# A change to a kernel

A Trainium2 kernel in raw Bass. Each change is traced through the code before it is run; then its result is given, and at the end why.

## The inputs

From the reference program:

~~~python
kernel_name = 'mk_conv_preact_d1_conv_nhwc384_839e98'
_drawn_inputs = setup_inputs
def setup_inputs(seed: int = 0):
    np.random.seed(seed)
    _w = jnp.asarray
    def _rec_inputs():
        import jax
        import jax.numpy as jnp
        _gk = jax.random.key(seed)
        x = -0.000357 + 1 * jax.random.normal(jax.random.fold_in(_gk, 1), (16, 56, 56, 384), jnp.float32)
        return x
    x = _rec_inputs()
    def _L0_conv_setup():
        import jax, jax.numpy as jnp
        import numpy as np
        WS = 7
        HEADS = 12
        HEAD_DIM = 32
        EMBED = 384
        SHIFTED = True
        DISP = WS // 2
        N = WS * WS
        NEG = float('-inf')
        def _shift_masks():
            ul = np.zeros((N, N), np.float32)
            ul[-DISP * WS:, :-DISP * WS] = NEG
            ul[:-DISP * WS, -DISP * WS:] = NEG
            lr = np.zeros((WS, WS, WS, WS), np.float32)
            lr[:, -DISP:, :, :-DISP] = NEG
            lr[:, :-DISP, :, -DISP:] = NEG
            lr = lr.reshape(N, N)
            return (ul, lr)
        def _rel_indices():
            idx = np.array([[x, y] for x in range(WS) for y in range(WS)])
            rel = idx[None, :, :] - idx[:, None, :] + WS - 1
            return rel
        key = jax.random.key(seed)
        k1, k2, k3, k4, k5 = jax.random.split(key, 5)
        B, H, W = (16, 56, 56)
        x = jax.random.normal(k1, (B, H, W, EMBED), jnp.float32)
        w_qkv = jax.random.normal(k2, (3 * HEADS * HEAD_DIM, EMBED), jnp.float32) * 0.02
        pos_emb = jax.random.normal(k3, (2 * WS - 1, 2 * WS - 1), jnp.float32)
        w_out = jax.random.normal(k4, (EMBED, HEADS * HEAD_DIM), jnp.float32) * 0.02
        b_out = jax.random.normal(k5, (EMBED,), jnp.float32) * 0.02
        return {'x': x, 'w_qkv': w_qkv, 'pos_emb': pos_emb, 'w_out': w_out, 'b_out': b_out}
    _L0_conv_all = _L0_conv_setup()
    _L0_conv_in = {k: v for k, v in _L0_conv_all.items() if k in ('w_qkv', 'pos_emb', 'w_out', 'b_out', )}
    del _L0_conv_all
    return {
        "x": x,
        "L0_conv_w_qkv": _L0_conv_in["w_qkv"],
        "L0_conv_pos_emb": _L0_conv_in["pos_emb"],
        "L0_conv_w_out": _L0_conv_in["w_out"],
        "L0_conv_b_out": _L0_conv_in["b_out"],
    }
def setup_inputs(seed=0):
    import zlib
    import numpy as np
    out = dict(_drawn_inputs(seed))
    spreads = {}
    factors = {'L0_conv_b_out': 2.851}
    for name, (base, spread) in spreads.items():
        noise = np.random.default_rng([zlib.crc32(name.encode()), seed]).standard_normal(out[name].shape)
        drawn = base * np.exp(spread * noise) if base else spread * noise
        out[name] = jnp.asarray(drawn.astype(out[name].dtype))
    for name, factor in factors.items():
        out[name] = (out[name] * factor).astype(out[name].dtype)
    return out
~~~

## The kernel

This version passes the check below. Parts that the changes do not touch are left out, as marked.

~~~python
from contextlib import ExitStack
import numpy as np
import concourse.bass as bass
from concourse import mybir
B, H, W, C = 16, 56, 56, 384
WS, HEADS, HD = 7, 12, 32
DISP = WS // 2
N = WS * WS
NW = W // WS
ROWS = B * (H // WS)
PAIRS = NW // 2
PT = 2 * N
RT = NW * N
PAD = 64
KC = C // 128
GROUPS = 32
GC = C // GROUPS
EPS = 1e-5
HH = HEADS // 2
TALL = WS - DISP
BIG = 1e30
SP_, SLABS, ST = 112, 4, 7
HALVES = 2 * SLABS
IMG_ROWS = H // WS
LAST = ROWS // 2 - 1
CONSTS = [("ident", 128), ("perm_in", 2 * PT), ("perm_out", 256), ("flip", 128), ("mask_rows", 512),
# ... lines 27 to 32 left out
CONST_COLS = _at
BIAS_K = 64 + N + 5
# ... lines 35 to 38 left out
def constants():
# ... lines 40 to 43 left out
    for kind in range(2):
# ... lines 45 to 65 left out
    rows = t["mask_rows"].reshape(128, 4, 2, PAD)
# ... lines 67 to 85 left out
    return np.concatenate([t[n] for n, _ in CONSTS], axis=1)
def need(eng, sem, value):
    if isinstance(value, int) and value <= 0:
        return
    eng.wait_ge(sem, value)
FILL = [([("q", 0), ("k", 0)], [("q", 1)]),
        ([("k", 1), ("q", 2)], [("k", 2)]),
        ([("v", 0)], [("v", 1)]),
        ([("v", 2), ("v", 3)], [("x", 0), ("x", 1), ("x", 2)])]
STAT = {6: ("mean", 0), 7: ("var", 0)}
STAT_KINDS = ("mean", "var")
FZ, FZ_VAR = 15, 7
BS_MADE, SC_MADE = 13, 18
BN_AT = [6, 6, 6, 6, 4, 4, 0, 0]
def step_units(k):
    first, second = FILL[k % 4]
    return first + ([STAT[k]] if k in STAT else []), second
UNITS = sum(len(a) + len(b) for a, b in map(step_units, range(8)))
PRO_UNITS = 12 + 2 + 2 + 3 + 13
def unit_at(k, kind, i):
    n = sum(len(a) + len(b) for a, b in map(step_units, range(k)))
    a, b = step_units(k)
    return n + (a + b).index((kind, i))
ROW_FIRST = PRO_UNITS - 13
def v_unit(n, odd, p):
    if isinstance(n, int) and n == 0 and odd == 0:
        return ROW_FIRST + 6 + p
    k = (0 if odd else 4) + (2 if p < 2 else 3)
    return PRO_UNITS + UNITS * (n if odd else n - 1) + unit_at(k, "v", p)
def build(nc, x, w_qkv, pos, w_out, b_out, const, y):
    fp32, f16, bf16, i32 = mybir.dt.float32, mybir.dt.float16, mybir.dt.bfloat16, mybir.dt.int32
    ALU, ACT, AX = mybir.AluOpType, mybir.ActivationFunctionType, mybir.AxisListType
    RMAX = bass.bass_isa.ReduceOp.max
    xt = x.rearrange("b h (e s) c -> b (h e) s c", s=SLABS * ST)
    ctx = ExitStack()
    with ctx:
        def sb(name, shape, dt):
            return ctx.enter_context(nc.sbuf_tensor(name, shape, dt))
        def sem(name):
            return ctx.enter_context(nc.semaphore(name))
        cst = sb("cst", [128, CONST_COLS], fp32)
        def const_of(name, rows=128):
            a, b = CONST_AT[name]
            return cst[0:rows, a:b]
# ... lines 130 to 133 left out
        group = const_of("group").rearrange("p (c g) -> p c g", c=KC)
# ... lines 135 to 164 left out
        dev2 = sb("dev2", [SP_, SLABS, 2, GROUPS], fp32)
        meanb = sb("meanb", [128, GROUPS], fp32)
        varb = sb("varb", [128, GROUPS], fp32)
        root_v = sb("root_v", [128, GROUPS], fp32)
        rs0 = sb("rs0", [128, GROUPS], fp32)
        rs1 = sb("rs1", [128, GROUPS], fp32)
        rs2 = sb("rs2", [128, GROUPS], fp32)
        rs3 = sb("rs3", [128, GROUPS], fp32)
        spread = sb("spread", [128, KC, GROUPS], fp32)
        spread2 = sb("spread2", [128, KC, GROUPS], fp32)
        coef = sb("coef", [128, B + 2, 2 * KC], fp32)
# ... lines 176 to 190 left out
        pf = sb("pf", [128, HEADS, N], fp32)
        ph = sb("ph", [128, HEADS, 2 * PAD], f16)
        pl = sb("pl", [128, HEADS, 2 * PAD], f16)
# ... lines 194 to 197 left out
        ps_sa = ctx.enter_context(nc.psum_tensor("ps_sa", [128, 2, 512], fp32))
        ps_st = ctx.enter_context(nc.psum_tensor("ps_st", [128, 2, 512], fp32))
        ps_pv = ctx.enter_context(nc.psum_tensor("ps_pv", [128, 512], fp32))
        ps_post = ctx.enter_context(nc.psum_tensor("ps_post", [128, 512], fp32))
        ps_pj = [ctx.enter_context(nc.psum_tensor(f"ps_pj{i}", [128, 512], fp32)) for i in range(2)]
# ... lines 203 to 211 left out
        s_slab = sem("slab_loaded")
        s_bn = sem("slab_measured")
        s_fz = sem("statistics_step")
        s_pow = sem("variance_rooted")
        s_reached = sem("sp_waits_met")
        s_coef = sem("coefficients_made")
        s_load = [sem("row_loaded_even"), sem("row_loaded_odd")]
        s_stack = [sem("stacks_filled_even"), sem("stacks_filled_odd")]
        s_store = [sem(f"pair_stored_{i}") for i in range(8)]
# ... lines 221 to 224 left out
        s_xl = sem("x_low_written")
# ... lines 226 to 229 left out
        s_mh = sem("maxima_high")
        s_ml = sem("maxima_low")
        s_dm = sem("shift_tables_made")
        s_st = sem("transposed_scores_in_psum")
        s_ph = sem("probabilities_high")
        s_pl = sem("probabilities_low")
        s_pv = sem("attended_in_psum")
        s_rv = sem("sums_inverted")
        s_av = sem("attended_normalized")
# ... lines 239 to 243 left out
        STACK = 24 * 16
        LOADS = (2 * 3 + 4) * 16
        STORES = [32, 32, 32, 64]
        def unit_count(n, k, kind, i):
            return PRO_UNITS + UNITS * n + unit_at(k, kind, i) + 1
        def hi_index(n, k, kind, i):
            before = 10 + 20 * n + 10 * (k // 4)
            flat = [u for a, b in FILL for u in a + b if u[0] != "x"]
            return before + flat.index((kind, i))
        def x_units(n, k, c):
            return 6 + 6 * n + 3 * (k // 4) + c
        def x_free(n, odd):
            if isinstance(n, int) and n == 0 and not odd:
                return ROW_FIRST + 10
            return unit_count(n if odd else n - 1, 3 if odd else 7, "v", PAIRS - 1)
        def move_row(eng, dram_, tile_of, sems, pair, load, at):
            na, nb = TALL, DISP
            image, row_a, row_b = at
# ... lines 262 to 291 left out
        def _(sp):
# ... lines 293 to 306 left out
            def load_row(n, odd):
                at = rows_of(n, odd)
                for p in range(PAIRS):
                    move_row(sp, x, xs[:, odd, p, :], s_load[odd], p, True, at)
# ... lines 311 to 319 left out
            def reach(sem, value):
                if not (isinstance(value, int) and value <= 0):
                    sp.wait_ge(sem, value)
                    sp.sem_inc(s_reached, 1)
            def stack_row(b, done_units, free):
                reach(s_pjr, done_units)
                reach(s_st, free)
                for part, (qp, kp) in enumerate(((qkh, qkh), (qkl, qkh), (qkh, qkl))):
                    for g in range(4):
                        rows = slice(32 * g, 32 * g + 32)
                        to = slice(32 * part, 32 * part + 32)
                        sp.dma_start(qst[to, b, g, :, :], qp[rows, 0:KC, :]).then_inc(s_stack[b], 16)
                        sp.dma_start(kst[to, b, g, :, :], kp[rows, KC:2 * KC, :]).then_inc(s_stack[b], 16)
            stack_row(0, ROW_FIRST + 6, 0)
            def step(n, first=False, last=False):
                for k in range(8):
                    odd, p, t = k // 4, k % 4, 8 * n + k
                    if p == 1 and not last:
                        reach(s_xb, 8 * n + 4 * odd + 4)
                        reach(s_pj, ROW_FIRST + 13 if first and odd else
                             (ROW_FIRST if first else unit_count(n - 1, 4 * odd + 3, "x", 2)))
                        load_row(n + 1, odd)
                    if p == 2 and not (last and odd):
                        stack_row(1 - odd, unit_count(n, 4 * odd + 1, "k", 2), 8 * n + 4 * odd)
                    if k == 6 and not last:
                        m = n + 2
                        reach(s_bn, SLABS + 2 + n)
                        slab_at = (m & 3) * ST
                        img = ((m >> 2) + 1) & (B - 1)
                        sp.dma_start(sx[:, :, :], xt[img, :, bass.ds(slab_at, ST), :]).then_inc(s_slab, 16)
                    if not (first and k < 3):
                        store(t - 3, n, k - 3)
# ... lines 352 to 366 left out
        def _(pool):
# ... lines 368 to 377 left out
            nc.gpsimd.partition_all_reduce(gmax[:, :], amax[:, :], 128, RMAX).then_inc(s_gmax, 1)
            def x_low(unit, index, slot, b, c, used):
                pool.wait_ge(s_pjr, unit)
                pool.wait_ge(s_xh, index + 1)
                need(pool, s_pj, used)
                nc.gpsimd.tensor_tensor(xl[:, b, c, :, 0:N], xn[:, slot, :, :], xh[:, b, c, :, 0:N],
                                        ALU.subtract).then_inc(s_xl, 1)
            def residual(t, n, j, first=False):
                if j >= 8:
                    n, j = n + 1, j - 8
                pool.wait_ge(s_load[j // 4], LOADS * (n + 1))
                need(pool, s_store[j], STORES[j % 4] * n)
                nc.gpsimd.tensor_tensor(xb[:, j, :], xs[:, j // 4, j % 4, :], bout[:, :], ALU.add).then_inc(s_xb, 1)
            for c in range(KC):
                x_low(ROW_FIRST - KC + c + 1, c, c % 2, 0, c, 0)
            for c in range(KC):
                x_low(PRO_UNITS - KC + c + 1, KC + c, (KC + c) % 2, 1, c, 0)
            pool.wait_ge(s_pjr, 14)
            for j in range(3):
                residual(j, 0, j)
            def step(n, first=False, last=False):
                for k in range(8):
                    t = 8 * n + k
                    if not (last and k + 3 >= 8):
                        residual(t + 3, n, k + 3, first)
                    pool.wait_ge(s_ml, t + 1)
                    need(pool, s_st, t - 1)
                    nc.gpsimd.tensor_tensor(
                        dm[:, k % 2, :, :],
                        const_of("eye").unsqueeze(1).broadcast_to([128, 2 * HEADS, N]),
                        m2[:, k % 2, :, :].rearrange("p a h -> p (a h)").unsqueeze(2).broadcast_to([128, 2 * HEADS, N]),
                        ALU.mult).then_inc(s_dm, 1)
                    if k % 4 == 3 and not last:
                        for c in range(KC):
                            x_low(unit_count(n, k, "x", c), x_units(n, k, c), (k // 4 + c) % 2, k // 4, c,
                                  x_free(n, k // 4))
            step(0, first=True)
            with nc.gpsimd.Fori(1, LAST) as n:
                step(n)
            step(LAST, last=True)
        @block.scalar
        def _(act):
            def high(unit, kind, i, b, p_free, stack_sem, stack_need, bank):
                act.wait_ge(s_pj, unit)
                if kind == "v":
                    need(act, s_pv, p_free)
                    nc.scalar.activation(vh[:, b, i, :, 0:HD], ps_pj[bank][:, 0:C].rearrange("p (h d) -> p h d", h=HEADS),
                                         ACT.Copy).then_inc(s_hi, 1)
                else:
                    need(act, stack_sem, stack_need)
                    nc.scalar.activation(qkh[:, (KC if kind == "k" else 0) + i, :], ps_pj[bank][:, 0:RT],
                                         ACT.Copy).then_inc(s_hi, 1)
            def x_high(unit, slot, b, c, used):
                act.wait_ge(s_pjr, unit)
                need(act, s_pj, used)
                nc.scalar.activation(xh[:, b, c, :, 0:N], xn[:, slot, :, :], ACT.Copy).then_inc(s_xh, 1)
            def root(count):
                act.wait_ge(s_fz, count)
                nc.scalar.activation(root_v[:, :], varb[:, :], ACT.Sqrt).then_inc(s_pow, 1)
            act.wait_ge(s_init, 8)
            root(FZ_VAR)
            for c in range(KC):
                x_high(ROW_FIRST - KC + c + 1, c % 2, 0, c, 0)
            u = ROW_FIRST
            for kind, i in [v for a, b in FILL for v in a + b]:
                if kind == "x":
                    x_high(u + 1, (KC + i) % 2, 1, i, 0)
                else:
                    high(u + 1, kind, i, 0, 0, None, 0, u % 2)
                u += 1
            def units(n, k, part, first, last):
                base = PRO_UNITS + UNITS * n
                odd = k // 4
                for kind, i in step_units(k)[part]:
                    j = unit_at(k, kind, i)
                    if kind in STAT_KINDS:
                        continue
                    if kind == "x":
                        x_high(base + j + 1, (odd + i) % 2, odd, i, x_free(n, odd))
                    else:
                        high(base + j + 1, kind, i, 1 - odd, 8 * n + 4 * odd - 4 + i + 1,
                             s_stack[odd], STACK * (n + 1), j % 2)
            def step(n, first=False, last=False):
                for k in range(8):
                    t = 8 * n + k
                    if not (first and k < 3):
                        attended_high(t - 3)
                    if not (last and k >= 4):
                        units(n, k, 0, first, last)
                    if not (first and k < 1):
                        probabilities(t - 1)
                    if not (last and (k >= 4 or k == 3)):
                        units(n, k, 1, first, last)
                    if k == 7 and not last:
                        root(FZ * (n + 1) + FZ_VAR)
            def attended_high(t):
                act.wait_ge(s_at, t + 1)
                need(act, s_out, t)
                nc.scalar.activation(ath[:, :, :], at_out[:, :, 0:PT], ACT.Copy).then_inc(s_ah, 1)
            def probabilities(t):
                act.wait_ge(s_st, t + 1)
                need(act, s_pl, t)
                nc.scalar.activation(pf[:, :, :].rearrange("p (a h) n -> p a (h n)", a=2), ps_st[:, :, 0:HH * N], ACT.Exp,
                                     scale=sc[:, 0:1])
                need(act, s_pv, t)
                for w in range(2):
                    rows = slice(w * PAD, (w + 1) * PAD)
                    e = nc.scalar.activation(
                        ph[rows, :, w * PAD:w * PAD + N].rearrange("p (a h) n -> p a h n", a=2),
                        ps_st[rows, :, 0:HH * N].rearrange("p a (h n) -> p a h n", h=HH), ACT.Exp, scale=sc[rows, 0:1])
                e.then_inc(s_ph, 1)
            act.wait_ge(s_pre, SC_MADE)
            step(0, first=True)
            with nc.scalar.Fori(1, LAST) as n:
# ... lines 492 to 499 left out
        def _(dve):
# ... lines 501 to 558 left out
            def measure(slab_slot, groups, done):
                for g in groups:
                    last = nc.vector.bn_stats(st6[:, slab_slot, g, :], sx[:, :, g * GC:(g + 1) * GC])
                if done:
                    last.then_inc(s_bn, 1)
            def stat_sums():
                nc.vector.tensor_reduce(red1[:, :], st6[:, :, :, 1:5:3].rearrange("p s g e -> p g s e"), AX.XY,
                                        ALU.add).then_inc(s_fz, 1)
                nc.vector.tensor_reduce(red2[:, :], st6[:, :, :, 2:6:3].rearrange("p s g e -> p g s e"), AX.XY,
                                        ALU.add).then_inc(s_fz, 1)
            def stat_mean(unit, bank, base):
                dve.wait_ge(s_pj, unit)
                nc.vector.tensor_copy(meanb[:, :], ps_pj[bank][:, 0:GROUPS]).then_inc(s_pjr, 1)
                dve.wait_ge(s_pjr, unit)
                nc.vector.tensor_tensor(dev[:, :, :, :], st6[:, :, :, 1:5:3].rearrange("p s g e -> p s e g"),
                                        meanb[0:SP_, :].unsqueeze(1).unsqueeze(1).broadcast_to([SP_, SLABS, 2, GROUPS]),
                                        ALU.subtract).then_inc(s_fz, 1)
                dve.wait_ge(s_fz, base + 3)
                nc.vector.tensor_tensor(dev2[:, :, :, :], dev[:, :, :, :], dev[:, :, :, :], ALU.mult).then_inc(s_fz, 1)
                dve.wait_ge(s_fz, base + 4)
                nc.vector.tensor_reduce(red3[:, :], dev2[:, :, :, :].rearrange("p s e g -> p g (s e)"), AX.X,
                                        ALU.add).then_inc(s_fz, 1)
                dve.wait_ge(s_fz, base + 5)
                nc.vector.scalar_tensor_tensor(red4[:, :], red2[:, :], 2.0 / (ST * GC), red3[:, :], ALU.mult,
                                               ALU.add).then_inc(s_fz, 1)
            def stat_var(unit, bank):
                dve.wait_ge(s_pj, unit)
                nc.vector.tensor_scalar(varb[:, :], ps_pj[bank][:, 0:GROUPS], EPS, None, ALU.add).then_inc(s_pjr, 1)
                dve.wait_ge(s_pjr, unit)
                nc.vector.tensor_copy(rs2[:, :], varb[:, :]).then_inc(s_fz, 1)
            def stat_coef(slot, base, roots):
                dve.wait_ge(s_pow, roots)
                nc.vector.reciprocal(rs0[:, :], root_v[:, :]).then_inc(s_fz, 1)
                nc.vector.tensor_tensor(spread[:, :, :], group, meanb[:, :].unsqueeze(1).broadcast_to([128, KC, GROUPS]),
                                        ALU.mult).then_inc(s_fz, 1)
                dve.wait_ge(s_fz, base + 8)
                nc.vector.tensor_tensor(rs1[:, :], rs0[:, :], rs0[:, :], ALU.mult).then_inc(s_fz, 1)
                dve.wait_ge(s_fz, base + 9)
                nc.vector.tensor_reduce(coef[:, slot, 0:KC], spread[:, :, :], AX.X, ALU.add).then_inc(s_fz, 1)
                dve.wait_ge(s_fz, base + 10)
                nc.vector.tensor_tensor(rs2[:, :], rs1[:, :], varb[:, :], ALU.mult).then_inc(s_fz, 1)
                dve.wait_ge(s_fz, base + 12)
                nc.vector.tensor_scalar(rs1[:, :], rs2[:, :], -0.5, 1.5, ALU.mult, ALU.add).then_inc(s_fz, 1)
                dve.wait_ge(s_fz, base + 13)
                nc.vector.tensor_tensor(rs3[:, :], rs1[:, :], rs0[:, :], ALU.mult).then_inc(s_fz, 1)
                dve.wait_ge(s_fz, base + 14)
                nc.vector.tensor_tensor(spread2[:, :, :], group, rs3[:, :].unsqueeze(1).broadcast_to([128, KC, GROUPS]),
                                        ALU.mult).then_inc(s_fz, 1)
                dve.wait_ge(s_fz, base + 15)
                nc.vector.tensor_reduce(coef[:, slot, KC:2 * KC], spread2[:, :, :], AX.X, ALU.add).then_inc(s_coef, 1)
            for s in range(SLABS):
                dve.wait_ge(s_slab, 16 * (s + 1))
                measure(s, range(GROUPS), True)
            dve.wait_ge(s_bn, SLABS)
            stat_sums()
            stat_mean(u + 1, u % 2, 0)
            stat_var(u + 2, (u + 1) % 2)
            stat_coef(0, 0, 1)
            u += 2
            dve.wait_ge(s_slab, 16 * (SLABS + 1))
            measure(0, range(GROUPS), True)
            dve.wait_ge(s_coef, 1)
            def x_norm(unit, bank, index, slot, img, c):
                dve.wait_ge(s_pj, unit)
                need(dve, s_xh, index - 1)
                need(dve, s_xl, index - 1)
                nc.vector.tensor_scalar(xn[:, slot, :, :].rearrange("p w n -> p (w n)"), ps_pj[bank][:, 0:RT],
                                        coef[:, img, c:c + 1], coef[:, img, KC + c:KC + c + 1],
                                        ALU.subtract, ALU.mult).then_inc(s_pjr, 1)
            def low(bank, hi, kind, i, b, p_free, stack_sem, stack_need):
                dve.wait_ge(s_hi, hi)
                if kind == "v":
                    need(dve, s_pv, p_free)
                    nc.vector.tensor_tensor(vl[:, b, i, :, :], ps_pj[bank][:, 0:C].rearrange("p (h d) -> p h d", h=HEADS),
                                            vh[:, b, i, :, 0:HD], ALU.subtract).then_inc(s_pjr, 1)
                else:
                    need(dve, stack_sem, stack_need)
                    a = (KC if kind == "k" else 0) + i
                    nc.vector.tensor_tensor(qkl[:, a, :], ps_pj[bank][:, 0:RT], qkh[:, a, :], ALU.subtract).then_inc(s_pjr, 1)
            for c in range(KC):
                x_norm(u + 1, u % 2, c, c % 2, 0, c)
                u += 1
            h = 0
            for kind, i in [v for a, b in FILL for v in a + b]:
                if kind == "x":
                    x_norm(u + 1, u % 2, KC + i, (KC + i) % 2, 0, i)
                else:
# ... lines 646 to 649 left out
            def units(n, k, part, first):
                base, odd = PRO_UNITS + UNITS * n, k // 4
                for kind, i in step_units(k)[part]:
                    j = unit_at(k, kind, i)
                    if kind == "x":
                        if i == 0:
                            dve.wait_ge(s_coef, n + 1)
                        x_norm(base + j + 1, j % 2, x_units(n, k, i), (odd + i) % 2, (n + 1) >> 2, i)
                    elif kind == "mean":
                        stat_mean(base + j + 1, j % 2, FZ * (n + 1))
                    elif kind == "var":
                        stat_var(base + j + 1, j % 2)
                    else:
                        low(j % 2, hi_index(n, k, kind, i) + 1, kind, i, 1 - odd,
                            8 * n + 4 * odd - 4 + i + 1, s_stack[odd], STACK * (n + 1))
            def logits(t, n, k):
                dve.wait_ge(s_sa, t + 1)
                bias = bc[:, bias_kind(n, k // 4, k % 4), :]
                nc.vector.tensor_tensor(lg[:, :, :, :], ps_sa[:, :, 0:HH * N].rearrange("p a (h n) -> p a h n", h=HH),
                                        bias.unsqueeze(1).unsqueeze(1).broadcast_to([128, 2, HH, N]),
                                        ALU.add).then_inc(s_lg, 1)
            def attended_low(t):
                dve.wait_ge(s_ah, t + 1)
                need(dve, s_out, t)
                nc.vector.tensor_tensor(atl[:, :, :], at_out[:, :, 0:PT], ath[:, :, :], ALU.subtract).then_inc(s_al, 1)
            def maxima(t, k):
                dve.wait_ge(s_lg, t + 1)
                nc.vector.tensor_reduce(mx[:, k % 2, :], lg[:, :, :, :].rearrange("p a h n -> p (a h) n"), AX.X,
                                        ALU.max).then_inc(s_mx, 1)
            def maxima_high(t, k):
                dve.wait_ge(s_mx, t + 1)
                need(dve, s_dm, t - 1)
                nc.vector.tensor_copy(m2[:, k % 2, 0, :], mx[:, k % 2, :]).then_inc(s_mh, 1)
            def maxima_low(t, k):
                dve.wait_ge(s_mh, t + 1)
                nc.vector.tensor_tensor(m2[:, k % 2, 1, :], mx[:, k % 2, :], m2[:, k % 2, 0, :], ALU.subtract).then_inc(s_ml, 1)
            def invert(t):
                dve.wait_ge(s_pv, t + 1)
                nc.vector.reciprocal(rv[:, :], pv_out[:, :, HD]).then_inc(s_rv, 1)
            def normalize(t):
                dve.wait_ge(s_rv, t + 1)
                need(dve, s_at, t)
                nc.vector.tensor_tensor(av[:, :, :], pv_out[:, :, 0:HD], rv[:, :].unsqueeze(2).broadcast_to([128, HEADS, HD]),
                                        ALU.mult).then_inc(s_av, 1)
            def output(t, j):
                dve.wait_ge(s_out, t + 1)
                dve.wait_ge(s_xb, t + 1)
                nc.vector.scalar_tensor_tensor(xb[:, j % 8, :], ps_post[0:PT, 0:C], sc[0:PT, 2:3], xb[:, j % 8, :],
                                               ALU.mult, ALU.add).then_inc(s_fin, 1)
            def split_probabilities(t):
                dve.wait_ge(s_ph, t + 1)
                need(dve, s_pv, t)
                for w in range(2):
                    rows, cols = slice(w * PAD, (w + 1) * PAD), slice(w * PAD, w * PAD + N)
                    e = nc.vector.tensor_tensor(pl[rows, :, cols], pf[rows, :, :], ph[rows, :, cols], ALU.subtract)
                e.then_inc(s_pl, 1)
            def step(n, first=False, last=False):
                at = 0
                for k in range(8):
                    t = 8 * n + k
                    logits(t, n, k)
                    if not (first and k < 3):
                        attended_low(t - 3)
                    maxima(t, k)
                    if not last and k == 0:
                        dve.wait_ge(s_slab, 16 * (SLABS + 2 + n))
                    if not last and BN_AT[k]:
                        measure((n + 1) & 3, range(at, at + BN_AT[k]), at + BN_AT[k] == GROUPS)
                        at += BN_AT[k]
                    maxima_high(t, k)
                    if not last and k == 6:
                        dve.wait_ge(s_bn, SLABS + 2 + n)
                        stat_sums()
                    if not (last and k >= 4):
                        units(n, k, 0, first)
                    maxima_low(t, k)
                    if not (first and k < 2):
                        invert(t - 2)
                        normalize(t - 2)
                    if not (first and k < 3):
                        output(t - 3, k - 3)
                    if not (first and k < 1):
                        split_probabilities(t - 1)
                    if not (last and (k >= 4 or k == 3)):
                        units(n, k, 1, first)
                    if not last and k == 7:
                        stat_coef(((n + 1) >> 2) + 1, FZ * (n + 1), n + 2)
            step(0, first=True)
            with nc.vector.Fori(1, LAST) as n:
                step(n)
# ... lines 740 to 753 left out
        def _(pe):
            mm = nc.tensor.matmul
            def bank_free(unit):
                need(pe, s_pjr, unit - 2)
# ... lines 758 to 775 left out
            def stat_unit(kind, unit, bank, fz):
                bank_free(unit)
                pe.wait_ge(s_fz, fz)
                mm(ps_pj[bank][:, 0:GROUPS], const_of("mean_of", SP_), (red1 if kind == "mean" else red4)[:, :],
                   start=True, stop=True).then_inc(s_pj, 1)
# ... lines 781 to 783 left out
            def x_unit(unit, bank, b, c, loaded):
                bank_free(unit)
                pe.wait_ge(s_load[b], loaded)
                for p in range(PAIRS):
                    m = nc.tensor.transpose(ps_pj[bank][:, p * PT:(p + 1) * PT], xs[:, b, p, c * 128:(c + 1) * 128],
                                            perm_in[:, 1 if p == PAIRS - 1 else 0, :])
                m.then_inc(s_pj, 1)
            def project_unit(unit, bank, kind, i, b, x_ready):
                bank_free(unit)
                pe.wait_ge(s_xh, x_ready)
                pe.wait_ge(s_xl, x_ready)
                for c in range(KC):
                    for n_, (xa, wa) in enumerate(((xh, wh), (xh, wl), (xl, wh))):
# ... lines 797 to 805 left out
            for c in range(KC):
                x_unit(u + 1, u % 2, 0, c, LOADS)
                u += 1
            for kind, i in [v for a, b in FILL for v in a + b]:
                if kind == "x":
                    x_unit(u + 1, u % 2, 1, i, LOADS)
                else:
                    project_unit(u + 1, u % 2, kind, i, 0, KC)
                u += 1
            def units(n, k, part, first):
                base, odd = PRO_UNITS + UNITS * n, k // 4
                for kind, i in step_units(k)[part]:
                    j = unit_at(k, kind, i)
                    if kind == "x":
                        x_unit(base + j + 1, j % 2, odd, i, LOADS * (n + 2))
                    elif kind in STAT_KINDS:
                        stat_unit(kind, base + j + 1, j % 2, FZ * (n + 1) + (2 if kind == "mean" else 6))
                    else:
                        project_unit(base + j + 1, j % 2, kind, i, 1 - odd, 6 * n + 6 + 3 * odd)
# ... lines 825 to 841 left out
            def transposed_scores(t, n, k):
                odd, p = k // 4, k % 4
                pe.wait_ge(s_dm, t + 1)
                need(pe, s_ph, t)
                kind = bias_kind(n, odd, p)
# ... lines 847 to 855 left out
                m.then_inc(s_st, 1)
            def attend(t, n, k):
                odd, p = k // 4, k % 4
                pe.wait_ge(s_pl, t + 1)
                pe.wait_ge(s_pjr, v_unit(n, odd, p) + 1)
                need(pe, s_av, t)
                for h in range(HEADS):
                    mm(pv_out[:, h, :], ph[:, h, :], vh[:, odd, p, h, :], start=True, stop=False, skip_group_check=True)
                    mm(pv_out[:, h, 0:HD], ph[:, h, :], vl[:, odd, p, h, :], start=False, stop=False, skip_group_check=True)
                    m = mm(pv_out[:, h, :], pl[:, h, :], vh[:, odd, p, h, :], start=False, stop=True, skip_group_check=True)
                m.then_inc(s_pv, 1)
            def transpose_attended(t, k):
                pe.wait_ge(s_av, t + 1)
                need(pe, s_fin, t)
                for c in range(KC):
                    m = nc.tensor.transpose(at_out[:, c, :],
                                            av[:, 4 * c:4 * c + 4, :].rearrange("p h d -> p (h d)"),
                                            perm_out[:, 1 if k % 4 == PAIRS - 1 else 0, :])
                m.then_inc(s_at, 1)
            def project_out(t):
                pe.wait_ge(s_al, t + 1)
                for c in range(KC):
                    for n_, (a, w) in enumerate(((ath, woh), (ath, wol), (atl, woh))):
                        m = mm(ps_post[0:PT, 0:C], a[:, c, :], w[:, c, :], start=c == 0 and n_ == 0,
                               stop=c == KC - 1 and n_ == 2)
                m.then_inc(s_out, 1)
            def back(n, k, lag):
                return (n, k - lag) if k >= lag else (n - 1, k - lag + 8)
            def step(n, first=False, last=False):
                for k in range(8):
                    t = 8 * n + k
                    scores(t, n, k)
                    if not (first and k < 3):
                        transpose_attended(t - 3, k - 3 + 8)
                    if not (last and k >= 4):
                        units(n, k, 0, first)
                    if not (first and k < 2):
                        attend(t - 2, *back(n, k, 2))
                    if not (first and k < 1):
                        transposed_scores(t - 1, *back(n, k, 1))
                    if not (first and k < 3):
                        project_out(t - 3)
                    if not (last and (k >= 4 or k == 3)):
                        units(n, k, 1, first)
            pe.wait_ge(s_init, 8)
            pe.wait_ge(s_zero, 1)
            pe.wait_ge(s_bias, 6)
            step(0, first=True)
            with nc.tensor.Fori(1, LAST) as n:
# ... lines 905 to 916 left out
def kernel(x, L0_conv_w_qkv, L0_conv_pos_emb, L0_conv_w_out, L0_conv_b_out):
# ... lines 918 to 923 left out
    args = [nc.dram_tensor(k, a.shape, mybir.dt.from_np(a.dtype), kind="ExternalInput").ap() for k, a in arrays.items()]
    out = nc.dram_tensor("out", (B, H, W, C), mybir.dt.float32, kind="ExternalOutput").ap()
# ... lines 926 to 929 left out
~~~

## The check

Each version is built for the chip and then run in the instruction-level simulator with its race detector on. The run must end, and the outputs must be finite and agree with the reference within bounds. A version can fail by a data race, a semaphore race, a deadlock, NaN or inf, wrong values, a read of memory that it has not written, or a refusal by the build. The simulator fills memory that was never written with NaN and refuses most reads of bytes that still belong to an earlier tile.

## Change 1, to the kernel above

~~~diff
--- before.py
+++ after.py
@@ -90,13 +90,14 @@
     eng.wait_ge(sem, value)
 FILL = [([("q", 0), ("k", 0)], [("q", 1)]),
         ([("k", 1), ("q", 2)], [("k", 2)]),
-        ([("v", 0)], [("v", 1)]),
-        ([("v", 2), ("v", 3)], [("x", 0), ("x", 1), ("x", 2)])]
-STAT = {6: ("mean", 0), 7: ("var", 0)}
+        ([("v", 0)], [("x", 0), ("v", 1)]),
+        ([("x", 1), ("v", 2), ("x", 2)], [("v", 3)])]
+ROW_UNITS = [u for a, b in FILL for u in a + b]
+STAT = {5: ("mean", 0), 6: ("var", 0)}
 STAT_KINDS = ("mean", "var")
-FZ, FZ_VAR = 15, 7
+FZ, FZ_VAR = 22, 7
 BS_MADE, SC_MADE = 13, 18
-BN_AT = [6, 6, 6, 6, 4, 4, 0, 0]
+BN_AT = [7, 7, 6, 6, 6, 0, 0, 0]
 def step_units(k):
     first, second = FILL[k % 4]
     return first + ([STAT[k]] if k in STAT else []), second
@@ -109,7 +110,7 @@
 ROW_FIRST = PRO_UNITS - 13
 def v_unit(n, odd, p):
     if isinstance(n, int) and n == 0 and odd == 0:
-        return ROW_FIRST + 6 + p
+        return ROW_FIRST + ROW_UNITS.index(("v", p))
     k = (0 if odd else 4) + (2 if p < 2 else 3)
     return PRO_UNITS + UNITS * (n if odd else n - 1) + unit_at(k, "v", p)
 def build(nc, x, w_qkv, pos, w_out, b_out, const, y):
@@ -165,11 +166,9 @@
         dev2 = sb("dev2", [SP_, SLABS, 2, GROUPS], fp32)
         meanb = sb("meanb", [128, GROUPS], fp32)
         varb = sb("varb", [128, GROUPS], fp32)
-        root_v = sb("root_v", [128, GROUPS], fp32)
         rs0 = sb("rs0", [128, GROUPS], fp32)
         rs1 = sb("rs1", [128, GROUPS], fp32)
         rs2 = sb("rs2", [128, GROUPS], fp32)
-        rs3 = sb("rs3", [128, GROUPS], fp32)
         spread = sb("spread", [128, KC, GROUPS], fp32)
         spread2 = sb("spread2", [128, KC, GROUPS], fp32)
         coef = sb("coef", [128, B + 2, 2 * KC], fp32)
@@ -212,9 +211,7 @@
         s_slab = sem("slab_loaded")
         s_bn = sem("slab_measured")
         s_fz = sem("statistics_step")
-        s_pow = sem("variance_rooted")
         s_reached = sem("sp_waits_met")
-        s_coef = sem("coefficients_made")
         s_load = [sem("row_loaded_even"), sem("row_loaded_odd")]
         s_stack = [sem("stacks_filled_even"), sem("stacks_filled_odd")]
         s_store = [sem(f"pair_stored_{i}") for i in range(8)]
@@ -232,7 +229,7 @@
         s_dm = sem("shift_tables_made")
         s_st = sem("transposed_scores_in_psum")
         s_ph = sem("probabilities_high")
-        s_pl = sem("probabilities_low")
+        s_pl = [sem("probabilities_low_first"), sem("probabilities_low_second")]
         s_pv = sem("attended_in_psum")
         s_rv = sem("sums_inverted")
         s_av = sem("attended_normalized")
@@ -248,13 +245,12 @@
             return PRO_UNITS + UNITS * n + unit_at(k, kind, i) + 1
         def hi_index(n, k, kind, i):
             before = 10 + 20 * n + 10 * (k // 4)
-            flat = [u for a, b in FILL for u in a + b if u[0] != "x"]
-            return before + flat.index((kind, i))
+            return before + [u for u in ROW_UNITS if u[0] != "x"].index((kind, i))
         def x_units(n, k, c):
             return 6 + 6 * n + 3 * (k // 4) + c
         def x_free(n, odd):
             if isinstance(n, int) and n == 0 and not odd:
-                return ROW_FIRST + 10
+                return ROW_FIRST + ROW_UNITS.index(("v", PAIRS - 1)) + 1
             return unit_count(n if odd else n - 1, 3 if odd else 7, "v", PAIRS - 1)
         def move_row(eng, dram_, tile_of, sems, pair, load, at):
             na, nb = TALL, DISP
@@ -341,7 +337,7 @@
                         load_row(n + 1, odd)
                     if p == 2 and not (last and odd):
                         stack_row(1 - odd, unit_count(n, 4 * odd + 1, "k", 2), 8 * n + 4 * odd)
-                    if k == 6 and not last:
+                    if k == 5 and not last:
                         m = n + 2
                         reach(s_bn, SLABS + 2 + n)
                         slab_at = (m & 3) * ST
@@ -391,13 +387,20 @@
             for c in range(KC):
                 x_low(ROW_FIRST - KC + c + 1, c, c % 2, 0, c, 0)
             for c in range(KC):
-                x_low(PRO_UNITS - KC + c + 1, KC + c, (KC + c) % 2, 1, c, 0)
+                x_low(ROW_FIRST + ROW_UNITS.index(("x", c)) + 1, KC + c, (KC + c) % 2, 1, c, 0)
             pool.wait_ge(s_pjr, 14)
             for j in range(3):
                 residual(j, 0, j)
+            def split_probabilities(t):
+                pool.wait_ge(s_ph, t + 1)
+                need(pool, s_pv, t)
+                nc.gpsimd.tensor_tensor(pl[PAD:, :, PAD:PAD + N], pf[PAD:, :, :], ph[PAD:, :, PAD:PAD + N],
+                                        ALU.subtract).then_inc(s_pl[1], 1)
             def step(n, first=False, last=False):
                 for k in range(8):
                     t = 8 * n + k
+                    if not (first and k < 2):
+                        split_probabilities(t - 2)
                     if not (last and k + 3 >= 8):
                         residual(t + 3, n, k + 3, first)
                     pool.wait_ge(s_ml, t + 1)
@@ -407,14 +410,16 @@
                         const_of("eye").unsqueeze(1).broadcast_to([128, 2 * HEADS, N]),
                         m2[:, k % 2, :, :].rearrange("p a h -> p (a h)").unsqueeze(2).broadcast_to([128, 2 * HEADS, N]),
                         ALU.mult).then_inc(s_dm, 1)
-                    if k % 4 == 3 and not last:
-                        for c in range(KC):
+                    for kind, c in step_units(k)[0] + step_units(k)[1]:
+                        if kind == "x" and not (last and k >= 4):
                             x_low(unit_count(n, k, "x", c), x_units(n, k, c), (k // 4 + c) % 2, k // 4, c,
                                   x_free(n, k // 4))
             step(0, first=True)
             with nc.gpsimd.Fori(1, LAST) as n:
                 step(n)
             step(LAST, last=True)
+            split_probabilities(8 * (LAST + 1) - 2)
+            split_probabilities(8 * (LAST + 1) - 1)
         @block.scalar
         def _(act):
             def high(unit, kind, i, b, p_free, stack_sem, stack_need, bank):
@@ -431,15 +436,11 @@
                 act.wait_ge(s_pjr, unit)
                 need(act, s_pj, used)
                 nc.scalar.activation(xh[:, b, c, :, 0:N], xn[:, slot, :, :], ACT.Copy).then_inc(s_xh, 1)
-            def root(count):
-                act.wait_ge(s_fz, count)
-                nc.scalar.activation(root_v[:, :], varb[:, :], ACT.Sqrt).then_inc(s_pow, 1)
             act.wait_ge(s_init, 8)
-            root(FZ_VAR)
             for c in range(KC):
                 x_high(ROW_FIRST - KC + c + 1, c % 2, 0, c, 0)
             u = ROW_FIRST
-            for kind, i in [v for a, b in FILL for v in a + b]:
+            for kind, i in ROW_UNITS:
                 if kind == "x":
                     x_high(u + 1, (KC + i) % 2, 1, i, 0)
                 else:
@@ -466,17 +467,16 @@
                         units(n, k, 0, first, last)
                     if not (first and k < 1):
                         probabilities(t - 1)
-                    if not (last and (k >= 4 or k == 3)):
+                    if not (last and k >= 4):
                         units(n, k, 1, first, last)
-                    if k == 7 and not last:
-                        root(FZ * (n + 1) + FZ_VAR)
             def attended_high(t):
                 act.wait_ge(s_at, t + 1)
                 need(act, s_out, t)
                 nc.scalar.activation(ath[:, :, :], at_out[:, :, 0:PT], ACT.Copy).then_inc(s_ah, 1)
             def probabilities(t):
                 act.wait_ge(s_st, t + 1)
-                need(act, s_pl, t)
+                for w in range(2):
+                    need(act, s_pl[w], t)
                 nc.scalar.activation(pf[:, :, :].rearrange("p (a h) n -> p a (h n)", a=2), ps_st[:, :, 0:HH * N], ACT.Exp,
                                      scale=sc[:, 0:1])
                 need(act, s_pv, t)
@@ -586,26 +586,33 @@
                 nc.vector.tensor_scalar(varb[:, :], ps_pj[bank][:, 0:GROUPS], EPS, None, ALU.add).then_inc(s_pjr, 1)
                 dve.wait_ge(s_pjr, unit)
                 nc.vector.tensor_copy(rs2[:, :], varb[:, :]).then_inc(s_fz, 1)
-            def stat_coef(slot, base, roots):
-                dve.wait_ge(s_pow, roots)
-                nc.vector.reciprocal(rs0[:, :], root_v[:, :]).then_inc(s_fz, 1)
-                nc.vector.tensor_tensor(spread[:, :, :], group, meanb[:, :].unsqueeze(1).broadcast_to([128, KC, GROUPS]),
-                                        ALU.mult).then_inc(s_fz, 1)
-                dve.wait_ge(s_fz, base + 8)
-                nc.vector.tensor_tensor(rs1[:, :], rs0[:, :], rs0[:, :], ALU.mult).then_inc(s_fz, 1)
-                dve.wait_ge(s_fz, base + 9)
-                nc.vector.tensor_reduce(coef[:, slot, 0:KC], spread[:, :, :], AX.X, ALU.add).then_inc(s_fz, 1)
-                dve.wait_ge(s_fz, base + 10)
-                nc.vector.tensor_tensor(rs2[:, :], rs1[:, :], varb[:, :], ALU.mult).then_inc(s_fz, 1)
-                dve.wait_ge(s_fz, base + 12)
-                nc.vector.tensor_scalar(rs1[:, :], rs2[:, :], -0.5, 1.5, ALU.mult, ALU.add).then_inc(s_fz, 1)
-                dve.wait_ge(s_fz, base + 13)
-                nc.vector.tensor_tensor(rs3[:, :], rs1[:, :], rs0[:, :], ALU.mult).then_inc(s_fz, 1)
-                dve.wait_ge(s_fz, base + 14)
-                nc.vector.tensor_tensor(spread2[:, :, :], group, rs3[:, :].unsqueeze(1).broadcast_to([128, KC, GROUPS]),
-                                        ALU.mult).then_inc(s_fz, 1)
-                dve.wait_ge(s_fz, base + 15)
-                nc.vector.tensor_reduce(coef[:, slot, KC:2 * KC], spread2[:, :, :], AX.X, ALU.add).then_inc(s_coef, 1)
+            def stat_coef(slot, base, i):
+                v, y = varb[:, :], rs0[:, :]
+                if i == 0:
+                    ins = nc.vector.tensor_scalar(rs1[:, :].bitcast(i32), v.bitcast(i32), 1, None, ALU.logical_shift_right)
+                elif i == 1:
+                    ins = nc.vector.tensor_scalar(y.bitcast(i32), rs1[:, :].bitcast(i32), -1.0, float(0x5F3759DF),
+                                                  ALU.mult, ALU.add)
+                elif i < 11 and i % 3 == 2:
+                    ins = nc.vector.scalar_tensor_tensor(rs1[:, :], y, -0.5, v, ALU.mult, ALU.mult)
+                elif i < 11 and i % 3 == 0:
+                    ins = nc.vector.tensor_tensor(rs2[:, :], rs1[:, :], y, ALU.mult)
+                elif i < 11:
+                    ins = nc.vector.scalar_tensor_tensor(y, rs2[:, :], 1.5, y, ALU.add, ALU.mult)
+                elif i == 11:
+                    ins = nc.vector.tensor_tensor(spread[:, :, :], group, meanb[:, :].unsqueeze(1).broadcast_to(
+                        [128, KC, GROUPS]), ALU.mult)
+                elif i == 12:
+                    ins = nc.vector.tensor_tensor(spread2[:, :, :], group, y.unsqueeze(1).broadcast_to(
+                        [128, KC, GROUPS]), ALU.mult)
+                elif i == 13:
+                    ins = nc.vector.tensor_reduce(coef[:, slot, 0:KC], spread[:, :, :], AX.X, ALU.add)
+                else:
+                    ins = nc.vector.tensor_reduce(coef[:, slot, KC:2 * KC], spread2[:, :, :], AX.X, ALU.add)
+                ins.then_inc(s_fz, 1)
+            def stat_step(slot, base, i):
+                dve.wait_ge(s_fz, base + FZ_VAR + i)
+                stat_coef(slot, base, i)
             for s in range(SLABS):
                 dve.wait_ge(s_slab, 16 * (s + 1))
                 measure(s, range(GROUPS), True)
@@ -613,11 +620,12 @@
             stat_sums()
             stat_mean(u + 1, u % 2, 0)
             stat_var(u + 2, (u + 1) % 2)
-            stat_coef(0, 0, 1)
+            for i in range(15):
+                stat_step(0, 0, i)
             u += 2
             dve.wait_ge(s_slab, 16 * (SLABS + 1))
             measure(0, range(GROUPS), True)
-            dve.wait_ge(s_coef, 1)
+            dve.wait_ge(s_fz, FZ)
             def x_norm(unit, bank, index, slot, img, c):
                 dve.wait_ge(s_pj, unit)
                 need(dve, s_xh, index - 1)
@@ -639,7 +647,7 @@
                 x_norm(u + 1, u % 2, c, c % 2, 0, c)
                 u += 1
             h = 0
-            for kind, i in [v for a, b in FILL for v in a + b]:
+            for kind, i in ROW_UNITS:
                 if kind == "x":
                     x_norm(u + 1, u % 2, KC + i, (KC + i) % 2, 0, i)
                 else:
@@ -653,7 +661,7 @@
                     j = unit_at(k, kind, i)
                     if kind == "x":
                         if i == 0:
-                            dve.wait_ge(s_coef, n + 1)
+                            dve.wait_ge(s_fz, FZ * (n + 1))
                         x_norm(base + j + 1, j % 2, x_units(n, k, i), (odd + i) % 2, (n + 1) >> 2, i)
                     elif kind == "mean":
                         stat_mean(base + j + 1, j % 2, FZ * (n + 1))
@@ -699,41 +707,52 @@
             def split_probabilities(t):
                 dve.wait_ge(s_ph, t + 1)
                 need(dve, s_pv, t)
-                for w in range(2):
-                    rows, cols = slice(w * PAD, (w + 1) * PAD), slice(w * PAD, w * PAD + N)
-                    e = nc.vector.tensor_tensor(pl[rows, :, cols], pf[rows, :, :], ph[rows, :, cols], ALU.subtract)
-                e.then_inc(s_pl, 1)
+                nc.vector.tensor_tensor(pl[0:PAD, :, 0:N], pf[0:PAD, :, :], ph[0:PAD, :, 0:N],
+                                        ALU.subtract).then_inc(s_pl[0], 1)
             def step(n, first=False, last=False):
-                at = 0
+                measured = 0
                 for k in range(8):
                     t = 8 * n + k
+                    def between(i):
+                        i += 10 * (k - 6) - 5
+                        if not last and 0 <= i < 15:
+                            stat_step(((n + 1) >> 2) + 1, FZ * (n + 1), i)
                     logits(t, n, k)
+                    between(0)
                     if not (first and k < 3):
                         attended_low(t - 3)
+                    between(1)
                     maxima(t, k)
+                    between(2)
                     if not last and k == 0:
                         dve.wait_ge(s_slab, 16 * (SLABS + 2 + n))
                     if not last and BN_AT[k]:
-                        measure((n + 1) & 3, range(at, at + BN_AT[k]), at + BN_AT[k] == GROUPS)
-                        at += BN_AT[k]
-                    maxima_high(t, k)
-                    if not last and k == 6:
+                        measure((n + 1) & 3, range(measured, measured + BN_AT[k]), measured + BN_AT[k] == GROUPS)
+                        measured += BN_AT[k]
+                    if not last and k == 5:
                         dve.wait_ge(s_bn, SLABS + 2 + n)
                         stat_sums()
+                    maxima_high(t, k)
+                    between(3)
                     if not (last and k >= 4):
                         units(n, k, 0, first)
+                    between(4)
                     maxima_low(t, k)
                     if not (first and k < 2):
                         invert(t - 2)
+                    between(5)
+                    if not (first and k < 2):
                         normalize(t - 2)
+                    between(6)
                     if not (first and k < 3):
                         output(t - 3, k - 3)
+                    between(7)
                     if not (first and k < 1):
                         split_probabilities(t - 1)
-                    if not (last and (k >= 4 or k == 3)):
+                    between(8)
+                    if not (last and k >= 4):
                         units(n, k, 1, first)
-                    if not last and k == 7:
-                        stat_coef(((n + 1) >> 2) + 1, FZ * (n + 1), n + 2)
+                    between(9)
             step(0, first=True)
             with nc.vector.Fori(1, LAST) as n:
                 step(n)
@@ -806,18 +825,18 @@
             for c in range(KC):
                 x_unit(u + 1, u % 2, 0, c, LOADS)
                 u += 1
-            for kind, i in [v for a, b in FILL for v in a + b]:
+            for kind, i in ROW_UNITS:
                 if kind == "x":
                     x_unit(u + 1, u % 2, 1, i, LOADS)
                 else:
                     project_unit(u + 1, u % 2, kind, i, 0, KC)
                 u += 1
-            def units(n, k, part, first):
+            def units(n, k, part, last):
                 base, odd = PRO_UNITS + UNITS * n, k // 4
                 for kind, i in step_units(k)[part]:
                     j = unit_at(k, kind, i)
                     if kind == "x":
-                        x_unit(base + j + 1, j % 2, odd, i, LOADS * (n + 2))
+                        x_unit(base + j + 1, j % 2, odd, i, LOADS * (n + (1 if last else 2)))
                     elif kind in STAT_KINDS:
                         stat_unit(kind, base + j + 1, j % 2, FZ * (n + 1) + (2 if kind == "mean" else 6))
                     else:
@@ -856,7 +875,8 @@
                 m.then_inc(s_st, 1)
             def attend(t, n, k):
                 odd, p = k // 4, k % 4
-                pe.wait_ge(s_pl, t + 1)
+                for w in range(2):
+                    pe.wait_ge(s_pl[w], t + 1)
                 pe.wait_ge(s_pjr, v_unit(n, odd, p) + 1)
                 need(pe, s_av, t)
                 for h in range(HEADS):
@@ -888,15 +908,15 @@
                     if not (first and k < 3):
                         transpose_attended(t - 3, k - 3 + 8)
                     if not (last and k >= 4):
-                        units(n, k, 0, first)
+                        units(n, k, 0, last)
                     if not (first and k < 2):
                         attend(t - 2, *back(n, k, 2))
                     if not (first and k < 1):
                         transposed_scores(t - 1, *back(n, k, 1))
                     if not (first and k < 3):
                         project_out(t - 3)
-                    if not (last and (k >= 4 or k == 3)):
-                        units(n, k, 1, first)
+                    if not (last and k >= 4):
+                        units(n, k, 1, last)
             pe.wait_ge(s_init, 8)
             pe.wait_ge(s_zero, 1)
             pe.wait_ge(s_bias, 6)
~~~

### Trace

1. Hunks, in order.
- `FILL`, `ROW_UNITS`: order q0 k0 q1 k1 q2 k2 v0 x0 v1 x1 v2 x2 v3. `STAT` moves to k=5, 6. `FZ`=22. `BN_AT` ends at k=4.
- `v_unit`, `hi_index`, `x_free`: indices come from `ROW_UNITS`.
- Removed: `root_v`, `rs3`, `s_pow`, `s_coef`. `s_pl` becomes a pair.
- SP: the slab load into `sx` moves to k=5.
- Pool: new `split_probabilities` on partitions 64:128 of `pf`, `ph`, `pl`; `x_low` follows the unit order; two tail splits.
- ACT: `root` is removed; both `s_pl` are waited on; part 1 of k=3 runs in the last step.
- DVE: 15 `stat_step`s on `rs0..rs2`, `spread`, `spread2`, `coef`; waits on `s_fz`; the split covers rows 0:64.
- PE: `units` takes `last`; `attend` waits on both `s_pl`.

2. Unit numbers. `ROW_FIRST`=19, `PRO_UNITS`=32, `UNITS`=28. Both base terms are even, so bank `j % 2` keeps alternating. `v_unit` looks for v0, v1 in k=2 or 6 and for v2, v3 in k=3 or 7, where `FILL` has them. `("x", 2)` is in k=3 and `("k", 2)` in k=1, so SP's `unit_count` calls resolve. The first six units are q and k, matching `ROW_FIRST + 6`. `x_free(0,0)` = 19+12+1 = 32, which is v3, the last prologue reader of buffer 0.

3. `s_fz` count. Sums give 2, mean 4, var 1, coefficient steps 15, for a total of 22 = `FZ`. `between`: k=5 gives i−15<0. k=6 gives steps 0..4 at `between(5..9)`, after `stat_var` in part 0. k=7 gives steps 5..14. Step i waits `base+7+i`, which is every earlier increment, so each same-engine read follows a completion. PE waits base+2 (mean, k=5), and `stat_sums` now precedes it with only `scores(t)` and `transpose_attended` upstream. Removed waits were `s_pow` and `s_coef`. `s_fz >= FZ*(n+1)` at x0 replaces the `s_coef` wait there, and in trip 63 it asks 1408 = 22 + 63·22, which is reached. Only DVE increments `s_fz`.

4. Can `meanb`, `varb`, `rs2` be overwritten under a reader? Step 11 reads `meanb` at k=7 of trip n. The next write is at k=5 of n+1, after `dve.wait_ge(s_fz, FZ * (n + 1))` at k=2 of that trip has seen all 22. The same wait covers `varb` and the `rs2` copy at k=6. `rs1` is first written at step 0 and `rs0` at step 1, before any read.

5. `coef`. Trip n writes slot ((n+1)>>2)+1 and reads slot (n+1)>>2, so they never coincide. Slot 1 is last written at n=2 and first read at n=3, behind the wait for 88. The last trip now reads slot 16, written at n=59..62 and inside 18 slots.

6. Arithmetic. The shift is exact in raw-bit mode, as the Trainium skill's "DVE: scalar operands, raw-bit mode, write accounting and state across instructions" states. Step 1 computes in fp32, so values near 1.06e9 are rounded by about 64 to 128 units, a relative 1e-5 on a seed that is already 3% off. The result is below 2^31. Steps 2..10 form y·(1.5 − 0.5·v·y²) three times: error 3.4e-2, 1.8e-3, 5e-6, then fp32 level. `varb` is a sum of squares plus EPS, so it is positive. Whether the builder takes the integer immediate `1` and int32 views with float scalars, the Trainium skill does not say; this stays a small open risk.

7. x units ahead of v units: does writing `xh`/`xl` hit a buffer in use? At k=2, 3 x writes buffer 0 while projections read buffer 1. Buffer 0 was last read by v3 at k=7 of n−1, and `x_free` gives that unit to both `x_high` and `x_low`. At k=6, 7 the wait is v3 of k=3. In the prologue, x writes buffer 1 and projections read buffer 0 after count 3. For `xn`, index 6+6n+3·odd+c has parity odd+c, equal to the slot. x2 needs `s_xh`, `s_xl` ≥ index−1, which is x0's count, and x0's `x_low` stands in pool step k=2.

8. `xs`. PE's x0 at k=2 waits `LOADS*(n+2)`. SP issues that load at k=1 after `s_xb >= 8n+4`, made in pool step 8n, and after the previous x2, still the last x unit. Neither depends on PE step k=2. In the last trip no load follows, and `LOADS*64` was reached by the load of trip 62; those x results are unused.

9. Pool split. The operands are SBUF only, all starting at partition 64. Reads of `pf`, `ph` follow `pool.wait_ge(s_ph, t + 1)`; the `pf` activation precedes the incrementing one on ACT's FIFO queue. ACT's rewrite waits on both `s_pl[w] >= t`. The `pl` write follows `need(pool, s_pv, t)`, and `attend` waits on both halves. DVE and pool touch disjoint partitions. The initial zeroing of `pl` is left out; if it is behind `s_zero`, PE's wait on it precedes `s_st` and hence `s_ph`.

10. Is there a cycle through pool? Trip 0:
- Pool step 2 does split(0), needing `s_ph` 1 from ACT step 1.
- PE step 2 runs attend(0), then transposed_scores(1), which needs dm(1) from pool step 1.
- ACT probabilities(1) needs `s_pl[1]` ≥ 1, now given. DVE does split(1), then x0's `x_norm`.
- Pool finishes step 2 with dm(2) and `x_low` x0, then split(1) with `s_ph` 2 and `s_pv` 1.
- DVE step 3 runs x1, v2, x2 needing only x0's low, then `maxima_low(3)`, which releases dm(3) and the lows of x1, x2.
- PE step 4 needs `s_xl` ≥ 9, given by those lows, which need nothing from step 4.

k=6, 7 repeat this with the var unit added. v3's `p_free` is 8n at k=3, met by attend(8n−1) in PE step 8n+1. Every wait points backward.

11. Tail. In-loop pool splits end at t=509, and the two added ones are 510 and 511, so `s_pl[1]` reaches 512. probabilities(511) needs 511, from split(510), which needs `s_ph` 511 and `s_pv` 510. In the last trip PE, ACT, DVE and pool all run units for k<4, so `s_pj`, `s_pjr`, `s_xh`, `s_xl` stay in step, and v3 is produced.

12. Slab. `BN_AT` sums to 32 at k=4, which raises `s_bn` to 6+n. SP's `reach(s_bn, SLABS + 2 + n)` guards the `sx` load at k=5, and DVE waits the same count before `stat_sums`. The next `measure` into `st6` comes after step waits that cover the sums and `dev`. The tails of the ACT, DVE, PE and SP blocks and `store` are left out.

13. Weighing. No printed line shows a race, a cycle or a wrong count. The riskiest new access is pool's use of `pf`/`ph`/`pl` rows 64:128, closed by `pool.wait_ge(s_ph, t + 1)`, `need(pool, s_pv, t)` and `need(act, s_pl[w], t)`. What remains is a possible build refusal of the int32 steps. The version is expected to pass.

Verdict before the run: it passes the check (chance of passing: 77 in 100).

### Result

The version failed with a data race.

~~~text
RaceCondition: Serialization hazard (Pool instruction with Q7 core 4 reading SBUF partitions 64-79 then Pool instruction with Q7 core 0 reading SBUF partitions 64-79): the earlier instruction is Pool instruction #28 and engine Pool is only synchronized with Pool instructions through #26 when the current instruction issues; two Q7 cores both reading, or both writing, the same 16 SBUF partitions at the same time can corrupt data and hang the Pool engine (seen on trn2 hardware). Make the Pool engine wait for the earlier instruction's completion before it issues the current one.
Earlier instruction:
I-866 :  PL TensorTensor wait:S[maxima_low]>=2 out=[dt.bfloat16@dm_set+1176:[[2352, 128], [1, 1176]]] in=[dt.float32@cst_set+1467:[[1996, 128], [0, 24], [1, 49]], dt.bfloat16@m2_set+24:[[48, 128], [1, 24], [0, 49]]] op=AluOpType.mult  update:S[shift_tables_made]++1
Current instruction:
I-868 :  PL TensorTensor wait:S[probabilities_high]>=1 out=[dt.float16@pl_set+98368:[[1536, 64], [128, 12], [1, 49]]] in=[dt.float32@pf_set+37632:[[588, 64], [1, 588]], dt.float16@ph_set+98368:[[1536, 64], [128, 12], [1, 49]]] op=AluOpType.subtract  update:S[probabilities_low_second]++1
~~~

## Trying a fix

The message pairs the `dm` multiply of pool step k=1 (instruction #28, `maxima_low` >= 2, 128 partitions from 0, so Q7 core 4 has 64-79) with split(0) at k=2 (`probabilities_high` >= 1). The change's `pl[PAD:, ...]`, `pf[PAD:, ...]` and `ph[PAD:, ...]` start at partition 64, so cores are counted from there and core 0 takes 64-79. Pool is synchronized only through #26. A following full-width Pool instruction meets the mirror hazard. Step 9 noted the start at 64 but not its core mapping. A repair can supply either completion waits on both sides of every split or one core mapping throughout. Exchanging the halves gives the mapping: Pool takes 0:64 from partition 0, cores 0-3, and DVE takes 64:128. The two tail splits call the same function.

~~~diff
--- before.py
+++ after.py
@@ -395,6 +395,6 @@
                 pool.wait_ge(s_ph, t + 1)
                 need(pool, s_pv, t)
-                nc.gpsimd.tensor_tensor(pl[PAD:, :, PAD:PAD + N], pf[PAD:, :, :], ph[PAD:, :, PAD:PAD + N],
-                                        ALU.subtract).then_inc(s_pl[1], 1)
+                nc.gpsimd.tensor_tensor(pl[0:PAD, :, 0:N], pf[0:PAD, :, :], ph[0:PAD, :, 0:N],
+                                        ALU.subtract).then_inc(s_pl[0], 1)
             def step(n, first=False, last=False):
                 for k in range(8):
@@ -708,6 +708,6 @@
                 dve.wait_ge(s_ph, t + 1)
                 need(dve, s_pv, t)
-                nc.vector.tensor_tensor(pl[0:PAD, :, 0:N], pf[0:PAD, :, :], ph[0:PAD, :, 0:N],
-                                        ALU.subtract).then_inc(s_pl[0], 1)
+                nc.vector.tensor_tensor(pl[PAD:, :, PAD:PAD + N], pf[PAD:, :, :], ph[PAD:, :, PAD:PAD + N],
+                                        ALU.subtract).then_inc(s_pl[1], 1)
             def step(n, first=False, last=False):
                 measured = 0
~~~

Every printed Pool compute operand now starts at partition 0, so each group of 16 partitions always belongs to the same core. Each semaphore moves with its half, and both `probabilities` and `attend` wait on both, so counts and order stay. No space is added. The DVE inputs share start partition 64, as they did before the change. The remaining risk is a later fault hidden by this early stop, in the x units, the seed arithmetic or left-out lines. Chance of passing: 83 in 100.

The patched version passed the check.

The patched version passed, so the hazard is gone in the simulator; it was not run on a chip. The patch cures the fault by giving each group of 16 partitions one core, and it adds no wait. Both engines keep a half of the split, so nothing of the change is given up but which engine takes which half. The two tail calls are mended through the same function, and no other printed Pool instruction needs it.

## Why change 1 failed

The deciding rule comes from the message: two cores must not both read, or both write, the same 16 partitions at once. The Trainium skill's "GPSIMD Engine Reference" adds that consecutive Pool instructions are no barrier between cores. Before the change every printed Pool compute instruction started at partition 0, so each group stayed with one core, which takes its instructions in order. The message reports corruption and hangs seen on trn2 hardware; a chip run of this kernel: not run.

The trace in hindsight. Step 9 went wrong by omission. Its sentence "The operands are SBUF only, all starting at partition 64." is true of the split, but it then checked only waits against other engines on `pf`, `ph` and `pl`, and never looked at the split's neighbours on Pool.

The printed pool `step` puts the split directly behind the `dm` write (at k=3, 4, 7 and later k=0 behind `x_low`, the last trip's k=7 excepted) and ahead of `residual` where there is one. None of the split's waits names `s_dm` or `s_xl`. It was the only printed Pool compute instruction not starting at partition 0, which should have raised the question of which core serves it. Step 10 listed this order but only for cycles, and step 13 called the access closed; its "No printed line shows a race" was false.

A small correction to step 6: the seed values near 1.06e9 and the constant near 1.6e9 have fp32 spacing 64 and 128, so they round by at most 32 and 64 units; the step's conclusion holds. The int32 steps flagged as a build risk stand in the patched version and built.

To carry over. When a GPSIMD compute instruction is added whose operands start at another partition than those of other Pool instructions, check which core serves each 16 partitions. Against this hazard nothing is needed where the mapping agrees, or where the two touch no common 16 partitions.
